# Expert weight prefetch deepened from four buffers to twelve, placed in SBUF left over from the earlier phases

A Trainium2 kernel in raw Bass, reviewed for correctness before it was run.

## The reference

~~~python
import numpy as np
import jax
import jax.numpy as jnp
def _softmax(x, axis=-1):
    return jax.nn.softmax(x, axis=axis)
def _gelu(x):
    return jax.nn.gelu(x, approximate=True)
def _silu(x):
    return jax.nn.silu(x)
def _sigmoid(x):
    return jax.nn.sigmoid(x)
def _layernorm(x, axis=-1, eps=1e-05):
    m = jnp.mean(x, axis=axis, keepdims=True)
    v = jnp.var(x, axis=axis, keepdims=True)
    return (x - m) / jnp.sqrt(v + eps)
def _scatter_add(tgt, idx, src, axis=0):
    return tgt.at[idx].add(src)
def _segment_sum(src, seg, n):
    return jax.ops.segment_sum(src, seg, n)
kernel_name = 'mk_adaln_ffn_d2_seqx_r8_b7771c'
def setup_inputs(seed: int=0):
    np.random.seed(seed)
    _w = jnp.asarray
    def _rec_inputs():
        import jax
        import jax.numpy as jnp
        _rk = jax.random.key(seed)
        x = -0.000125 + 0.9999 * jax.random.normal(jax.random.fold_in(_rk, 1), (64, 32, 256), jnp.float32)
        _lenS = 32 - jax.random.randint(jax.random.fold_in(_rk, 7), (64,), 0, max(1, 32 // 4) + 1, jnp.int32)
        _lenS2 = 32 - jax.random.randint(jax.random.fold_in(_rk, 8), (64,), 0, max(1, 32 // 4) + 1, jnp.int32)
        itok_B_0_7 = jax.random.randint(jax.random.fold_in(_rk, 11), (64,), 0, 8, jnp.int32)
        fside_8xS_0 = -0.00162727 + 0.0609077 * jax.random.normal(jax.random.fold_in(_rk, 12), (8, 32), jnp.float32)
        itok_B_0_15 = jax.random.randint(jax.random.fold_in(_rk, 13), (64,), 0, 16, jnp.int32)
        return (x, itok_B_0_7, fside_8xS_0, itok_B_0_15)
    x, itok_B_0_7, fside_8xS_0, itok_B_0_15 = _rec_inputs()
    def _L0_cond_setup():
        import jax, jax.numpy as jnp
        import numpy as np
        B, C, T = (64, 32, 256)
        D, N = (32, 8)
        key = jax.random.key(seed)
        k_x, k_s, k_w, k_b = jax.random.split(key, 4)
        scale = 1.0 / np.sqrt(C)
        x = jax.random.normal(k_x, (B, C, T), dtype=jnp.float32)
        subjects = jax.random.randint(k_s, (B,), 0, N, dtype=jnp.int64)
        weights = jax.random.normal(k_w, (N, C, D), dtype=jnp.float32) * scale
        bias = jax.random.normal(k_b, (N, D), dtype=jnp.float32) * scale
        return {'x': x, 'subjects': subjects, 'weights': weights, 'bias': bias}
    _L0_cond_all = _L0_cond_setup()
    _L0_cond_in = {k: v for k, v in _L0_cond_all.items() if k in ('weights',)}
    del _L0_cond_all
    def _L0_ffn_setup():
        import jax, jax.numpy as jnp
        import numpy as np
        B, S, D, K, R = (4, 256, 256, 8, 64)
        key = jax.random.key(seed)
        ks = jax.random.split(key, 7)
        x = jax.random.normal(ks[0], (B, S, D), dtype=jnp.float32)
        U = jax.random.normal(ks[1], (K, D, R), dtype=jnp.float32) * 0.02
        V = jax.random.normal(ks[2], (K, R, D), dtype=jnp.float32) * 0.02
        W1 = jax.random.normal(ks[3], (D, D), dtype=jnp.float32) * 0.02
        b1 = jnp.zeros((D,), dtype=jnp.float32)
        W2 = jax.random.normal(ks[4], (D, K), dtype=jnp.float32) * 0.02
        b2 = jnp.zeros((K,), dtype=jnp.float32)
        return {'x': x, 'U': U, 'V': V, 'W1': W1, 'b1': b1, 'W2': W2, 'b2': b2}
    _L0_ffn_all = _L0_ffn_setup()
    _L0_ffn_in = {k: v for k, v in _L0_ffn_all.items() if k in ('U', 'V', 'W1', 'b1', 'W2', 'b2')}
    del _L0_ffn_all
    def _L1_cond_setup():
        import jax, jax.numpy as jnp
        import numpy as np
        key = jax.random.key(seed)
        k1, k2, k3, k4 = jax.random.split(key, 4)
        B, S, IN, OUT, E = (64, 32, 256, 256, 16)
        bound = 1.0 / np.sqrt(IN)
        x = jax.random.normal(k1, (B, S, IN), dtype=jnp.float32)
        idx = jax.random.randint(k2, (B,), 0, E, dtype=jnp.int64)
        W = jax.random.uniform(k3, (E, IN, OUT), dtype=jnp.float32, minval=-bound, maxval=bound)
        b = jnp.full((E, OUT), 0.1, dtype=jnp.float32)
        return {'x': x, 'id': idx, 'W': W, 'b': b}
    _L1_cond_all = _L1_cond_setup()
    _L1_cond_in = {k: v for k, v in _L1_cond_all.items() if k in ('W', 'b')}
    del _L1_cond_all
    def _L1_ffn_setup():
        import jax, jax.numpy as jnp
        import numpy as np
        TOP_K = 6
        CAP_FACTOR = 2
        def _shared_swiglu(x, wg, wu, wd):
            return jax.nn.silu(x @ wg.T) * (x @ wu.T) @ wd.T
        key = jax.random.key(seed)
        ks = jax.random.split(key, 8)
        B, S, D, E, F, FS = (4, 256, 256, 64, 176, 352)
        scale = jnp.float32(0.02)
        return {'hidden_states': jax.random.normal(ks[0], (B, S, D), jnp.float32), 'gate_w': jax.random.normal(ks[1], (E, D), jnp.float32) * scale, 'w_gate': jax.random.normal(ks[2], (E, F, D), jnp.float32) * scale, 'w_up': jax.random.normal(ks[3], (E, F, D), jnp.float32) * scale, 'w_down': jax.random.normal(ks[4], (E, D, F), jnp.float32) * scale, 'sh_gate': jax.random.normal(ks[5], (FS, D), jnp.float32) * scale, 'sh_up': jax.random.normal(ks[6], (FS, D), jnp.float32) * scale, 'sh_down': jax.random.normal(ks[7], (D, FS), jnp.float32) * scale}
    _L1_ffn_all = _L1_ffn_setup()
    _L1_ffn_in = {k: v for k, v in _L1_ffn_all.items() if k in ('gate_w', 'w_gate', 'w_up', 'w_down', 'sh_gate', 'sh_up', 'sh_down')}
    del _L1_ffn_all
    return {'x': x, 'itok_B_0_7': itok_B_0_7, 'fside_8xS_0': fside_8xS_0, 'itok_B_0_15': itok_B_0_15, 'L0_cond_weights': _L0_cond_in['weights'], 'L0_ffn_U': _L0_ffn_in['U'], 'L0_ffn_V': _L0_ffn_in['V'], 'L0_ffn_W1': _L0_ffn_in['W1'], 'L0_ffn_b1': _L0_ffn_in['b1'], 'L0_ffn_W2': _L0_ffn_in['W2'], 'L0_ffn_b2': _L0_ffn_in['b2'], 'L1_cond_W': _L1_cond_in['W'], 'L1_cond_b': _L1_cond_in['b'], 'L1_ffn_gate_w': _L1_ffn_in['gate_w'], 'L1_ffn_w_gate': _L1_ffn_in['w_gate'], 'L1_ffn_w_up': _L1_ffn_in['w_up'], 'L1_ffn_w_down': _L1_ffn_in['w_down'], 'L1_ffn_sh_gate': _L1_ffn_in['sh_gate'], 'L1_ffn_sh_up': _L1_ffn_in['sh_up'], 'L1_ffn_sh_down': _L1_ffn_in['sh_down']}
def reference(x, itok_B_0_7, fside_8xS_0, itok_B_0_15, L0_cond_weights, L0_ffn_U, L0_ffn_V, L0_ffn_W1, L0_ffn_b1, L0_ffn_W2, L0_ffn_b2, L1_cond_W, L1_cond_b, L1_ffn_gate_w, L1_ffn_w_gate, L1_ffn_w_up, L1_ffn_w_down, L1_ffn_sh_gate, L1_ffn_sh_up, L1_ffn_sh_down):
    import jax
    import jax.numpy as jnp
    def _L0_cond_ref(x, subjects, weights, bias):
        import jax, jax.numpy as jnp
        import numpy as np
        B, C, T = (64, 32, 256)
        D, N = (32, 8)
        w = weights[subjects]
        b = bias[subjects]
        out = jnp.einsum('bct,bcd->bdt', x, w)
        out = out + b[:, :, None]
        return out
    def _L0_ffn_ref(x, U, V, W1, b1, W2, b2):
        import jax, jax.numpy as jnp
        import numpy as np
        B, S, D, K, R = (4, 256, 256, 8, 64)
        h = jax.nn.relu(jnp.einsum('bsd,de->bse', x, W1) + b1)
        alpha = jax.nn.softmax(jnp.einsum('bse,ek->bsk', h, W2) + b2, axis=-1)
        vx = jnp.einsum('krd,bsd->bskr', V, x)
        uvx = jnp.einsum('kdr,bskr->bskd', U, vx)
        out = jnp.einsum('bsk,bskd->bsd', alpha, uvx)
        return out
    def _L1_cond_ref(x, id, W, b):
        import jax, jax.numpy as jnp
        import numpy as np
        Wg = W[id]
        bg = b[id]
        out = jnp.einsum('bsi,bio->bso', x, Wg) + bg[:, None, :]
        return out
    def _L1_ffn_ref(hidden_states, gate_w, w_gate, w_up, w_down, sh_gate, sh_up, sh_down):
        import jax, jax.numpy as jnp
        import numpy as np
        TOP_K = 6
        CAP_FACTOR = 2
        def _shared_swiglu(x, wg, wu, wd):
            return jax.nn.silu(x @ wg.T) * (x @ wu.T) @ wd.T
        B, S, D = hidden_states.shape
        E = gate_w.shape[0]
        x = hidden_states.reshape(-1, D)
        N = x.shape[0]
        A = N * TOP_K
        C = CAP_FACTOR * ((A + E - 1) // E)
        scores = jax.nn.softmax(x @ gate_w.T, axis=-1)
        topk_w, topk_idx = jax.lax.top_k(scores, TOP_K)
        topk_w = topk_w / (topk_w.sum(-1, keepdims=True) + 1e-20)
        flat_e = topk_idx.reshape(-1)
        flat_w = topk_w.reshape(-1)
        order = jnp.argsort(flat_e)
        se = flat_e[order]
        st = order // TOP_K
        sw = flat_w[order]
        counts = jnp.bincount(flat_e, length=E)
        offsets = jnp.cumsum(counts) - counts
        pos = jnp.arange(A) - offsets[se]
        valid = pos < C
        pos_c = jnp.minimum(pos, C - 1)
        buf = jnp.zeros((E, C, D), x.dtype).at[se, pos_c].add(jnp.where(valid[:, None], x[st], jnp.zeros((), x.dtype)))
        g = jnp.einsum('ecd,efd->ecf', buf, w_gate)
        u = jnp.einsum('ecd,efd->ecf', buf, w_up)
        eo = jnp.einsum('ecf,edf->ecd', jax.nn.silu(g) * u, w_down)
        gathered = eo[se, pos_c] * (sw * valid.astype(sw.dtype))[:, None]
        y = jnp.zeros_like(x).at[st].add(gathered).reshape(B, S, D)
        return y + _shared_swiglu(hidden_states, sh_gate, sh_up, sh_down)
    x = x + _L0_ffn_ref(_L0_cond_ref(x, itok_B_0_7, L0_cond_weights, fside_8xS_0), L0_ffn_U, L0_ffn_V, L0_ffn_W1, L0_ffn_b1, L0_ffn_W2, L0_ffn_b2)
    x = x + _L1_ffn_ref(_L1_cond_ref(x, itok_B_0_15, L1_cond_W, L1_cond_b), L1_ffn_gate_w, L1_ffn_w_gate, L1_ffn_w_up, L1_ffn_w_down, L1_ffn_sh_gate, L1_ffn_sh_up, L1_ffn_sh_down)
    return x
_drawn_inputs = setup_inputs
def setup_inputs(seed=0):
    import zlib
    import numpy as np
    out = dict(_drawn_inputs(seed))
    spreads = {'L0_ffn_b1': (0.0, 0.1), 'L0_ffn_b2': (0.0, 0.1), 'L1_cond_b': (0.10000000149011612, 0.2)}
    factors = {}
    for name, (base, spread) in spreads.items():
        noise = np.random.default_rng([zlib.crc32(name.encode()), seed]).standard_normal(out[name].shape)
        drawn = base * np.exp(spread * noise) if base else spread * noise
        out[name] = jnp.asarray(drawn.astype(out[name].dtype))
    for name, factor in factors.items():
        out[name] = (out[name] * factor).astype(out[name].dtype)
    return out
~~~

## The kernel before

This version passed the check below.

Parts that the change does not touch are left out, as marked.

~~~python
from contextlib import ExitStack
import concourse.bass as bass
from concourse import mybir
F32 = mybir.dt.float32
BF16 = mybir.dt.bfloat16
I32 = mybir.dt.int32
U32 = mybir.dt.uint32
ALU = mybir.AluOpType
ACT = mybir.ActivationFunctionType
AX = mybir.AxisListType
P = 128
B, S, D = 64, 32, 256
N = B * S
NS0, NS1 = 8, 16
K0, R0 = 8, 64
E, TOPK, F, FS = 64, 6, 176, 352
CAP = 2 * ((N * TOPK + E - 1) // E)
DC = D // P
G = 4
GT = N // G
TG = GT // P
TT = N // P
BG = B // G
BT = P // S
KR = K0 * R0
KC = KR // P
TJ = CAP // P
H = P // 2
SPACED = CAP + H
SLOTS = E * SPACED
RW = 272
TOK, WGT, EID = D, D + 1, D + 1 + TOPK
QP = 32
K3 = 3 * QP
SR = 8
UN = 16
FR, FT = P, F - P
CU = 64
WROW = DC * (FR + CU + FT + FR) + D
SCH = [(0, P), (P, P), (2 * P, FS - 2 * P)]
UE = 4
UL = 16
ULP = 8
AHEAD = 5
SIZES = [n * H for n in range(1, CAP // H + 1)]
SIZE, UNUSED, LANDED = range(3)
READ = 4
assert TJ * P == CAP and G * GT == N
def program(nc, x, xT, idq0, idb0, idb1, w0, fs0, W1, b1, W2, b2, VT, UT, cW, cb, gT, wblk, wdt, sgu, sd, out):
    ctx = ExitStack()
    with ctx:
        def sb(name, shape, dt=F32):
            return ctx.enter_context(nc.sbuf_tensor(name, shape, dt))
        def sem(name):
            return ctx.enter_context(nc.semaphore(name))
        slots_d = nc.dram_tensor("slot_rows", [SLOTS, RW], F32).ap()
        acc = [nc.dram_tensor(f"acc{j}", [N, D], F32).ap() for j in range(2)]
        ident = sb("ident", [P, P])
        identb = sb("identb", [P, P], BF16)
        tri = sb("tri", [P, P], BF16)
        onesb = sb("onesb", [P, P], BF16)
        sel = sb("sel", [3 * K0, KR], BF16)
        iota64 = sb("iota64", [P, E])
# ... lines 64 to 80 left out
        maskq = sb("maskq", [P, NS0, TT], U32)
        bd = sb("bd", [P, TT, P])
        fs_s = sb("fs_s", [NS0, S])
        fs3 = sb("fs3", [K3, S], BF16)
        fsr = sb("fsr", [NS0, S])
        bias0 = sb("bias0", [K3, B, S], BF16)
        cTs = sb("cTs", [P, G, DC, GT])
        W1s = sb("W1s", [P, DC, D])
        b1s = sb("b1s", [P, DC])
        W2s = sb("W2s", [P, DC, K0])
        b2s = sb("b2s", [P, K0])
        VTs = sb("VTs", [P, DC, KR])
        UTs = sb("UTs", [P, KC, D])
        cbs = sb("cbs", [NS1, D])
        cbr = sb("cbr", [NS1, D])
# ... lines 96 to 103 left out
        xT_g = sb("xT_g", [P, DC, GT])
        h0T = sb("h0T", [P, DC, GT])
        hT = sb("hT", [P, DC, GT])
        lg = sb("lg", [P, TG, K0])
        lgm = sb("lgm", [P, TG])
# ... lines 109 to 111 left out
        alT = sb("alT", [3 * K0, GT], BF16)
        spread = sb("spread", [P, 2, GT])
        z = sb("z", [P, KC, GT])
        x1T = sb("x1T", [P, DC, GT])
        ctok = sb("ctok", [P, 2, TG, RW])
        Ls = sb("Ls", [P, TG, E])
        Lm = sb("Lm", [P, TG, E])
        v8 = sb("v8", [P, TG, 8])
        i8 = sb("i8", [P, TG, 8], U32)
        i8f = sb("i8f", [P, TG, 8])
        v8m = sb("v8m", [P, TG, 8])
        zs = sb("zs", [P, TG])
        s6 = sb("s6", [P, TG])
        OH = sb("OH", [P, TOPK, TG * E])
        M = sb("M", [P, TG * E], BF16)
        mc = sb("mc", [P, TG + 1, E], BF16)
        sa = sb("sa", [P, TG * E])
        sc = sb("sc", [P, TG * E])
        slf = sb("slf", [P, TOPK, TG])
        sli = sb("sli", [P, 2, TOPK, TG], I32)
        sil = sb("sil", [P, len(SCH), GT])
        hs = sb("hs", [P, len(SCH), GT])
        wall = hs[:, 0, 0:NS0 * S].rearrange("p (n s) -> p n s", s=S)
        gath0 = sil[:, 0, 0:TT * S].rearrange("p (t s) -> p t s", s=S)
        wb2 = sb("wb2", [P, 2, WROW])
        wt4 = sb("wt4", [P, UE, D])
        wb = [wb2[:, 0, :], wb2[:, 1, :]] + [t[:, :, :].rearrange("p k n -> p (k n)")[:, 0:WROW] for t in (h0T, hT)]
        wt = [wt4[:, i, :] for i in range(UE)]
        facts = sb("facts", [P, 3, E], I32)
        unused = sb("unused", [P, E])
        tiles_f = sb("tiles_f", [P, E])
        seen = sb("seen", [P, E])
        fl = sb("fl", [P, E])
        onesf = sb("onesf", [P, E])
        last_wait = sb("last_wait", [P, 2], I32)
        more = sb("more", [P, len(SIZES) - 1, E])
        sids = sb("sids", [P, SR, TJ], I32)
        wcol = sb("wcol", [P, SR, TJ])
        wk = sb("wk", [P, TJ, TOPK])
        cw_flat = cw[:, :, :, :].rearrange("p s k n -> p (s k n)")
        xg = cw_flat[:, 0:UE * TJ * RW].rearrange("p (u j d) -> p u j d", j=TJ, d=RW)
        xgT2 = sb("xgT2", [P, 2, DC, CAP])
        xgT = [xgT2[:, 0, :, :], xgT2[:, 1, :, :]] + [t[:, 0:DC * CAP].rearrange("p (k n) -> p k n", n=CAP) for t in (
            x_g[:, :, :].rearrange("p t d -> p (t d)"), xT_g[:, :, :].rearrange("p k n -> p (k n)"))]
        sg = sb("sg", [P, 2, CAP])
        hh = sb("hh", [P, 2, 2, CAP])
        yo = [t[:, b * TJ * D:(b + 1) * TJ * D].rearrange("p (j d) -> p j d", d=D)
              for t in (sil[:, :, :].rearrange("p c n -> p (c n)"), OH[:, :, :].rearrange("p k n -> p (k n)")) for b in range(2)]
        yin = [cw_flat[:, h * TT * D:(h + 1) * TT * D].rearrange("p (t d) -> p t d", d=D) for h in (1, 0)]
        assert UE * TJ * RW <= TT * D
        bank = [ctx.enter_context(nc.psum_tensor(f"bank{i}", [P, 512], F32)) for i in range(8)]
        bankb = bank[1][:, :].bitcast(BF16)
        COND = [6, 7, 2, 3]
        GUB = [4, 0, 2]
        def gcol(b, k, lo, n):
            o = k * (FR + CU + FT + FR) + lo
            return wb[b][:, o:o + n]
        def g_first(b, k): return gcol(b, k, 0, FR)
        def rest(b, k): return gcol(b, k, FR, CU + FT)
        def u_first(b, k): return gcol(b, k, FR + CU + FT, FR)
        def down_first(b): return wb[b][:, WROW - D:WROW]
        s_tick = sem("tick")
        s_const = sem("consts_made")
# ... lines 175 to 181 left out
        s_xT = sem("xT_loaded")
        s_mix = sem("mixed_in_psum")
        s_h0 = sem("h0_ready")
        s_hp = sem("hidden_in_psum")
        s_h = sem("hidden_ready")
        s_vx = sem("vx_in_psum")
# ... lines 188 to 203 left out
        s_cb3 = sem("bias1_parts_made")
        s_cp = sem("cond_rows_in_psum")
        s_cta = sem("cond_rows_ready_scalar")
        s_ctv = sem("cond_rows_ready_vector")
        s_cTp = sem("condT_in_psum")
        s_cTa = sem("condT_ready_scalar")
        s_cTv = sem("condT_ready_vector")
        s_cv = sem("sums_chain")
        s_rp = sem("router_logits_in_psum")
        s_m8 = sem("router_shifted")
        s_m8e = sem("router_exp_out")
        s_M = sem("choice_mask_ready")
        s_rk = sem("rank_in_psum")
        s_rkr = sem("rank_read")
        s_pair = sem("slots_ready")
        s_scat = [sem(f"rows_dispatched{q}") for q in range(2)]
        s_v = sem("vector_chain")
        s_sh = sem("shared_in_psum")
        s_sil = sem("shared_silu_ready")
        s_hs = sem("shared_hidden_ready")
        s_sdp = sem("shared_down_in_psum")
        s_sb = sem("shared_added")
        s_flags = sem("flags_ready")
        s_land = sem("rows_landed")
        s_fl = sem("flags_chain")
        s_wb = [sem(f"expert_weights_loaded{i}") for i in range(UE)]
        s_ids2 = sem("slot_ids_copied")
        s_wk = sem("slot_weights_masked")
        s_xg = [sem(f"expert_rows_loaded{i}") for i in range(UE)]
        s_xp = sem("tokensT_in_psum")
        s_xs = sem("tokensT_ready_scalar")
        s_xv = sem("tokensT_ready_vector")
        s_gu = sem("gate_up_in_psum")
        s_sg = sem("silu_ready")
        s_hh = sem("expert_hidden_ready")
        s_dp = sem("down_in_psum")
        s_ys = sem("rows_ready_scalar")
        s_yv = sem("rows_ready_vector")
        s_acc = [sem(f"rows_added{j}") for j in range(2)]
        s_yin = [[sem(f"sums{j}_loaded{q}") for q in range(G)] for j in range(2)]
        s_wz = sem("short_weights_padded")
        s_fin = sem("output_ready")
        s_out = sem("output_stored")
        def by_pieces(eng, size, work, done):
            with eng.If(size > 1):
                work(0, P)
                with eng.If(size > 2):
# ... lines 251 to 267 left out
        def notes(eng, ul=E):
            known = {}
            def get(what, e, u):
                lead = u % READ
                if (what, u - lead) not in known:
                    for old in [k for k in known if k[0] == what and k[1] < u - 3 * READ]:
                        del known[old]
                    known[what, u - lead] = nc.values_load_multi_w_load_instructions(
                        facts[0:1, what, bass.ds(e - lead, READ)], engines=[eng.engine],
                        skip_runtime_bounds_check_because="a count of conditions, or a row number clamped to the table by the minimum with CAP")[1]
                return known[what, u - lead][lead]
            def start(e, u):
                if u == (E - ul if isinstance(e, int) else 0) or u % ul == 0:
                    known.clear()
            return get, start
        def all_steps(eng, step, ul=E):
            if ul == E:
                for e in range(E):
                    step(e, e, first=e == 0)
                return
            loops = E // ul - 1
            with eng.Fori(0, loops) as i:
                for u in range(ul):
                    step(i * ul + u, u)
            for e in range(loops * ul, E):
                step(e, e)
        def weights(eng, e, b):
            eng.dma_start(wb[b], wblk[bass.ds(e, 1), :, :].rearrange("a p n -> p (a n)")).then_inc(s_wb[b], 16)
            eng.dma_start(wt[b][0:FT], wdt[bass.ds(e, 1), :, :].rearrange("a p n -> p (a n)")).then_inc(s_wb[b], 16)
        block = ctx.enter_context(nc.Block())
        LAND0 = 6
        @block.sync
        def _(sp):
# ... lines 301 to 306 left out
            sp.dma_start(x_g[:, :, :], x[0:GT, :].rearrange("(t p) d -> p t d", p=P)).then_inc(s_x, 16)
            sp.dma_start(W1s[:, :, :], W1.rearrange("(k p) n -> p k n", p=P)).then_inc(s_w, 16)
            sp.dma_start(b1s[:, :], b1).then_inc(s_w, 16)
            sp.dma_start(W2s[:, :, :], W2.rearrange("(k p) n -> p k n", p=P)).then_inc(s_w, 16)
            sp.dma_start(b2s[:, :], b2.rearrange("(a n) -> a n", a=1).to_broadcast([P, K0])).then_inc(s_w, 16)
            sp.dma_start(VTs[:, :, :], VT.rearrange("(k p) n -> p k n", p=P)).then_inc(s_w, 16)
            sp.dma_start(xT_g[:, :, :], xT[:, 0:GT].rearrange("(k p) n -> p k n", p=P)).then_inc(s_xT, 16)
            sp.dma_start(UTs[:, :, :], UT.rearrange("(k p) n -> p k n", p=P)).then_inc(s_w, 16)
            sp.dma_start(cbs[:, :], cb).then_inc(s_w, 16)
            sp.dma_start(gTs[:, :, :], gT.rearrange("(k p) n -> p k n", p=P)).then_inc(s_w, 16)
# ... lines 317 to 327 left out
            for g in range(G - 1):
                sp.wait_ge(s_mix, 2 * g + 2)
                sp.dma_start(x_g[:, :, :], x[(g + 1) * GT:(g + 2) * GT, :].rearrange("(t p) d -> p t d", p=P)).then_inc(s_x, 16)
                sp.wait_ge(s_x1, 2 * g + 2)
                sp.dma_start(xT_g[:, :, :], xT[:, (g + 1) * GT:(g + 2) * GT].rearrange("(k p) n -> p k n", p=P)).then_inc(s_xT, 16)
                for t in range(TG):
                    sp.wait_ge(s_cp, TG * g + t + 1)
                    cond_weights(g + 1, t)
            sp.wait_ge(s_wz, 1)
            weights(sp, 0, 0)
            weights(sp, 1, 1)
            sp.wait_ge(s_up, DC * G)
            weights(sp, 2, 2)
            weights(sp, 3, 3)
            sp.wait_ge(s_const, 3)
            sp.wait_ge(s_flags, 2)
            get, start = notes(sp, UL)
            def fill(e, u):
                sp.dma_start(slots_d[bass.ds(get(UNUSED, e, u), H), :], blank[:, :]).then_inc(s_unused[u % UN], 16)
            for e in range(UE + 3 + AHEAD):
                fill(e, e)
            for q in range(2):
                sp.wait_ge(s_scat[q], 16 * TOPK * TG * G // 2)
            def loads(e, u):
                def load(j, rows):
                    sp.dma_start(xg[0:rows, u % UE, j, :], slots_d[bass.ds(e * SPACED + j * P, rows), :]).then_inc(s_xg[u % UE], 16)
                size = get(SIZE, e, u)
                sp.wait_ge(s_unused[u % UN], (16 // UN) * (e - u % UN + UN))
                sp.sem_inc(s_tick, 1)
                by_pieces(sp, size, load, s_xg[u % UE])
            def rows_free(e):
                sp.wait_ge(s_xp, 2 * e + 2)
                sp.wait_ge(s_ids2, 2 * e + 2)
                sp.sem_inc(s_tick, 1)
            for e in range(UE):
                loads(e, e)
            for e in range(3):
                rows_free(e)
                loads(e + UE, e + UE)
            def step(e, u):
                start(e, u)
                if not (isinstance(e, int) and e >= E - UE - 3):
                    if not (isinstance(e, int) and e >= E - UE - 3 - AHEAD):
                        fill(e + UE + 3 + AHEAD, u + UE + 3 + AHEAD)
                    rows_free(e + 3)
# ... lines 373 to 384 left out
        def _(pool):
# ... lines 386 to 410 left out
            pool.memset(zrow[:, :], 0.0).then_inc(s_const, 1)
            pool.memset(wt4[:, :, :], 0.0).then_inc(s_wz, 1)
            pool.memset(hh[:, :, :, :], 0.0).then_inc(s_hz, 1)
            pool.wait_ge(s_x1, 2)
            pool.wait_ge(s_const, 5)
# ... lines 416 to 418 left out
            for g in range(G):
                if g:
                    pool.wait_ge(s_scat[(g - 1) % 2], ((g - 1) // 2 + 1) * 16 * TOPK * TG)
                pool.wait_ge(s_pair, g + 1)
                for t in range(TG):
                    for k in range(TOPK):
# ... lines 425 to 429 left out
            def scatters(e, u):
                def scatter(j, rows):
# ... lines 432 to 437 left out
                    pool.indirect_dma_start(acc[u % 2], bass.IndirectOffsetOnAxis(sids[0:rows, u % SR, j:j + 1], 0),
                                            yo[u % UE][0:rows, j, :], None, bounds_check=N - 1, oob_is_err=False, compute_op=ALU.add).then_inc(s_acc[u % 2], 16)
                size, landed = get(SIZE, e, u), pool.value_load(facts[0:1, LANDED, bass.ds(e, 1)], min_val=16, max_val=16 * (TJ * E + TJ))
                pool.wait_ge(s_acc[u % 2], landed)
# ... lines 442 to 454 left out
        def _(act):
            act.sem_inc(s_ys, 1)
            def hidden(g):
                act.wait_ge(s_mix, 2 * g + 1)
                act.activation(h0T[:, 0, :], bank[0][:, :], ACT.Copy).then_inc(s_h0, 1)
                for c in range(DC):
                    act.wait_ge(s_hp, 2 * g + 1 + c)
                    act.activation(hT[:, c, :], bank[2 + c][:, :], ACT.Relu, bias=b1s[:, c:c + 1]).then_inc(s_h, 1)
            def group(g):
                act.wait_ge(s_e, g + 1)
# ... lines 465 to 467 left out
                for c in range(KC):
                    act.wait_ge(s_sp, KC * g + c + 1)
                    if c >= 2:
                        act.wait_ge(s_z, KC * g + c - 1)
                    act.activation(spread[:, c % 2, :], bank[2 + c % 2][:, :], ACT.Copy).then_inc(s_spr, 1)
                for h in range(2):
                    act.wait_ge(s_x1p, 2 * g + h + 1)
# ... lines 475 to 478 left out
                for t in (0, 2):
                    act.wait_ge(s_cp, TG * g + t + 1)
                    act.activation(ctok[:, g % 2, t, 0:D], bank[COND[t]][:, 0:D], ACT.Copy).then_inc(s_cta, 1)
                act.wait_ge(s_cTp, 2 * g + 1)
                act.activation(cTs[:, g, :, 0:2 * P], bank[0][:, :].rearrange("p (k n) -> p k n", n=2 * P), ACT.Copy).then_inc(s_cTa, 1)
                act.wait_ge(s_m8, g + 1)
                act.activation(Lm[:, :, :], Lm[:, :, :], ACT.Exp).then_inc(s_m8e, 1)
                act.activation(v8m[:, :, :], v8m[:, :, :], ACT.Exp).then_inc(s_m8e, 1)
                if g < G - 1:
                    hidden(g + 1)
            hidden(0)
            for g in range(G):
                group(g)
            for g in range(G):
                for c, (lo, n) in enumerate(SCH):
                    act.wait_ge(s_sh, len(SCH) * g + c + 1)
                    if g:
                        act.wait_ge(s_hs, len(SCH) * (g - 1) + c + 1)
                    act.activation(sil[0:n, c, :], bank[GUB[c]][0:n, :], ACT.Silu).then_inc(s_sil, 1)
            def tokens(e, u):
                act.wait_ge(s_xp, 2 * e + 1)
                act.activation(xgT[u % UE][:, 0, :], bank[0][:, 0:CAP], ACT.Copy).then_inc(s_xs, 1)
            def step(e, u, first=False):
                act.wait_ge(s_gu, 3 * e + 1)
                act.activation(sg[:, 0, :], bank[2][:, 0:CAP], ACT.Silu).then_inc(s_sg, 1)
                act.wait_ge(s_gu, 3 * e + 2)
                act.activation(sg[0:FT, 1, :], bank[4][0:FT, 0:CAP], ACT.Silu).then_inc(s_sg, 1)
                if not first:
                    rows_out(e - 1, u - 1)
                if not (isinstance(e, int) and e >= E - 2):
                    tokens(e + 2, u + 2)
                if not first and not (isinstance(e, int) and e - 1 >= E - UE):
                    weights(act, e - 1 + UE, (u - 1) % UE)
            def rows_out(e, u):
                act.wait_ge(s_ids2, 2 * e + 2)
                act.wait_ge(s_land, LAND0 + e - 1)
                for j in range(2):
                    act.wait_ge(s_dp, 2 * e + 1 + j)
                    act.activation(yo[u % UE][:, j, :], bank[5 + j][:, 0:D], ACT.Copy, scale=wcol[:, u % SR, j:j + 1]).then_inc(s_ys, 1)
            tokens(0, 0)
            tokens(1, 1)
            all_steps(act, step)
            rows_out(E - 1, E - 1)
        @block.vector
        def _(dve):
            v = nc.vector
            links = [0]
            def link(ins):
                links[0] += 1
                ins.then_inc(s_v, 1)
                dve.wait_ge(s_v, links[0])
            def mixed(g):
                dve.wait_ge(s_mix, 2 * g + 2)
                v.tensor_copy(h0T[:, 1, :], bank[1][:, :]).then_inc(s_h0, 1)
            dve.sem_inc(s_yv, 1)
            v.memset(mc[:, :, :], 0.0)
# ... lines 535 to 537 left out
            v.memset(cb3[:, :], 0.0)
            v.memset(bd[:, :, :], 0.0)
            dve.wait_ge(s_const, 1)
            v.tensor_copy(iota64[:, :], iota_i[:, :])
# ... lines 542 to 555 left out
            def mixing(lo, hi):
# ... lines 557 to 559 left out
                for q in range(BT):
                    last = v.tensor_copy(bd[q * S:(q + 1) * S, lo:hi, q * S:(q + 1) * S], gath0[q * S:(q + 1) * S, lo:hi, :])
                last.then_inc(s_dve0, 1)
            def biases(lo, hi):
# ... lines 564 to 593 left out
            def slots_of_choices(g):
                link(v.tensor_tensor(sc[:, :], sc[:, :], sa[:, :], ALU.add))
                link(v.tensor_tensor(OH[:, :, :], OH[:, :, :], sc[:, :].unsqueeze(1).to_broadcast([P, TOPK, TG * E]), ALU.mult))
                link(v.reduce_sum(slf[:, :, :], OH[:, :, :].rearrange("p k (t e) -> p k t e", e=E), AX.X))
                v.tensor_copy(sli[:, g % 2, :, :], slf[:, :, :]).then_inc(s_pair, 1)
            def group(g):
                last_group = g == G - 1
# ... lines 601 to 615 left out
                for c in range(KC):
                    dve.wait_ge(s_vx, KC * g + c + 1)
                    dve.wait_ge(s_spr, KC * g + c + 1)
                    v.tensor_tensor(z[:, c, :], spread[:, c % 2, :], bank[4 + c][:, :], ALU.mult).then_inc(s_z, 1)
                dve.wait_ge(s_xT, 16 * g + 16)
                for c in range(DC):
                    dve.wait_ge(s_up, DC * g + c + 1)
                    v.tensor_tensor(x1T[:, c, :], xT_g[:, c, :], bank[c][:, :], ALU.add).then_inc(s_x1, 1)
                if g:
                    slots_of_choices(g - 1)
                if g >= 2:
                    dve.wait_ge(s_scat[g % 2], (g // 2) * 16 * TOPK * TG)
                for t in (1, 3):
                    dve.wait_ge(s_cp, TG * g + t + 1)
                    v.tensor_copy(ctok[:, g % 2, t, 0:D], bank[COND[t]][:, 0:D]).then_inc(s_ctv, 1)
                v.tensor_copy(ctok[:, g % 2, :, TOK].bitcast(I32), tokid[:, g * TG:(g + 1) * TG])
# ... lines 632 to 644 left out
                link(v.tensor_copy(i8f[:, :, :], i8[:, :, :]))
                if not last_group:
                    mixed(g + 1)
                for k in range(TOPK):
# ... lines 649 to 662 left out
                dve.wait_ge(s_m8e, 2 * g + 2)
                link(v.reduce_sum(zs[:, :], Lm[:, :, :], AX.X))
                link(v.reciprocal(zs[:, :], zs[:, :]))
                link(v.tensor_tensor(v8m[:, :, :], v8m[:, :, :], zs[:, :].unsqueeze(2).to_broadcast([P, TG, 8]), ALU.mult))
# ... lines 667 to 674 left out
                dve.wait_ge(s_rk, g + 1)
                v.tensor_scalar(sa[:, :], bank[6][:, TG * E:2 * TG * E], float(CAP), float(SLOTS), ALU.is_ge, ALU.mult)
                v.tensor_tensor(sc[:, :].rearrange("p (t e) -> p t e", e=E), bank[6][:, TG * E:2 * TG * E].rearrange("p (t e) -> p t e", e=E),
                                e_off[:, :].unsqueeze(1).to_broadcast([P, TG, E]), ALU.add).then_inc(s_rkr, 1)
                if last_group:
# ... lines 680 to 684 left out
                if last_group:
                    slots_of_choices(g)
            for g in range(G):
                group(g)
            steps = [1]
            def flink(ins):
                steps[0] += 1
                ins.then_inc(s_fl, 1)
                dve.wait_ge(s_fl, steps[0])
            dve.wait_ge(s_fl, 1)
            with nc.allow_low_precision(reason="counts up to 5 are exact"):
                v.reduce_sum(facts[:, SIZE, :], more[:, :, :].rearrange("p i e -> p e i"), AX.X).then_inc(s_flags, 1)
            v.tensor_tensor(facts[:, UNUSED, :], unused[:, :], e_off[:, :], ALU.add).then_inc(s_flags, 1)
            flink(v.tensor_tensor(tiles_f[:, :], more[:, SIZES.index(P), :], more[:, SIZES.index(2 * P), :], ALU.add))
            flink(v.tensor_scalar(tiles_f[:, :], tiles_f[:, :], 1.0, None, ALU.add))
            for u in range(2):
                last = v.tensor_tensor_scan(seen[:, u:E:2], onesf[:, 0:E:2], tiles_f[:, u:E:2], 0.0, ALU.mult, ALU.add)
            flink(last)
            flink(v.tensor_tensor(fl[:, :], seen[:, :], tiles_f[:, :], ALU.subtract))
            v.tensor_scalar(facts[:, LANDED, :], fl[:, :], 16.0, 16.0, ALU.mult, ALU.add)
            v.tensor_scalar(last_wait[:, :], seen[:, E - 2:E], 16.0, 16.0, ALU.mult, ALU.add).then_inc(s_flags, 1)
            dve.wait_ge(s_base, 2 * G)
            shared_add(0)
            for g in range(1, G):
                for c in range(len(SCH)):
                    shared_hidden(g, c)
                shared_add(g)
            def tokens(e, u):
                dve.wait_ge(s_xp, 2 * e + 2)
                v.tensor_copy(xgT[u % UE][:, 1, :], bank[1][:, 0:CAP]).then_inc(s_xv, 1)
            def slots(e, u):
                if not (isinstance(e, int) and e < SR):
                    dve.wait_ge(s_land, LAND0 + e - 6)
                    dve.sem_inc(s_tick, 1)
                v.tensor_copy(sids[:, u % SR, :], xg[:, u % UE, :, TOK].bitcast(I32)).then_inc(s_ids2, 1)
                if u:
                    dve.wait_ge(s_ids2, 2 * e + 1)
                    dve.sem_inc(s_tick, 1)
                v.scalar_tensor_tensor(wk[:, :, :], xg[:, u % UE, :, EID:EID + TOPK], iota64[:, bass.ds(e, 1)],
                                       xg[:, u % UE, :, WGT:WGT + TOPK], ALU.is_equal, ALU.mult).then_inc(s_wk, 1)
                dve.wait_ge(s_wk, e + 1)
                dve.sem_inc(s_tick, 1)
                v.reduce_sum(wcol[:, u % SR, :], wk[:, :, :], AX.X).then_inc(s_ids2, 1)
            def rows_out(e, u):
# ... lines 729 to 731 left out
                v.tensor_scalar(yo[u % UE][:, 2, :], bank[7][:, 0:D], wcol[:, u % SR, 2:3], None, ALU.mult).then_inc(s_yv, 1)
            def step(e, u, first=False):
                dve.wait_ge(s_gu, 3 * e + 2)
                dve.wait_ge(s_sg, 2 * e + 2)
                v.tensor_tensor(hh[0:FT, u % 2, 1, :], sg[0:FT, 1, :], bank[4][CU:CU + FT, 0:CAP], ALU.mult).then_inc(s_hh, 1)
                dve.wait_ge(s_gu, 3 * e + 3)
                v.tensor_tensor(hh[:, u % 2, 0, :], sg[:, 0, :], bank[3][:, 0:CAP], ALU.mult).then_inc(s_hh, 1)
                if not first:
                    rows_out(e - 1, u - 1)
                if not (isinstance(e, int) and e >= E - 2):
                    tokens(e + 2, u + 2)
                    slots(e + 2, u + 2)
# ... lines 744 to 758 left out
        def _(pe):
            mm, tr = nc.tensor.matmul, nc.tensor.transpose
            pe.wait_ge(s_bias0, 1)
            pe.wait_ge(s_dve0, 1)
# ... lines 763 to 767 left out
            def mix(g):
                pe.wait_ge(s_x, 16 * g + 16)
                for c in range(DC):
                    mm(bank[c][:, :], onesb[0:K3, :], bias0[:, g * BG:(g + 1) * BG, :].rearrange("p b s -> p (b s)"),
                       start=True, stop=False)
                    for t in range(TG):
                        last = mm(bank[c][:, t * P:(t + 1) * P], x_g[:, t, c * P:(c + 1) * P], bd[:, g * TG + t, :],
                                  start=False, stop=t == TG - 1)
                    last.then_inc(s_mix, 1)
                if g == 0:
                    pe.wait_ge(s_w, 16 * 8)
                pe.wait_ge(s_h0, 2 * g + 2)
                for o in range(DC):
                    for c in range(DC):
                        last = mm(bank[2 + o][:, :], W1s[:, c, o * P:(o + 1) * P], h0T[:, c, :], start=c == 0, stop=c == DC - 1)
                    last.then_inc(s_hp, 1)
                vx(0)
            def group(g):
# ... lines 786 to 802 left out
                def spread_alpha(c):
                    if c >= 2:
                        pe.wait_ge(s_spr, KC * g + c - 1)
                    mm(bank[2 + c % 2][:, :], sel[:, c * P:(c + 1) * P], alT[:, :], start=True, stop=True).then_inc(s_sp, 1)
                for c in range(3):
                    spread_alpha(c)
# ... lines 809 to 823 left out
                def cond(t):
# ... lines 825 to 828 left out
                    for c in range(DC):
                        for q in range(BT):
                            m = t * BT + q
                            last = mm(o[q * S:(q + 1) * S, 0:D], x1T[:, c, m * S:(m + 1) * S], cw[:, m, c, :],
                                      start=False, stop=c == DC - 1, tile_position=(0, q * S))
                    last.then_inc(s_cp, 1)
                def condT(t):
                    pe.wait_ge(s_ctv if t % 2 else s_cta, 2 * g + t // 2 + 1)
# ... lines 837 to 869 left out
                for t in range(TG):
                    mm(bank[6][:, o + t * E:o + (t + 1) * E], tri[:, :], M[:, t * E:(t + 1) * E], start=True, stop=False)
                    last = mm(bank[6][:, o + t * E:o + (t + 1) * E], onesb[:, :], mc[:, t, :], start=False, stop=True)
                if last_group:
                    last = mm(bank[6][:, 0:E], onesb[:, :], mc[:, TG, :], start=True, stop=True)
                last.then_inc(s_rk, 1)
            def shared_chunk(g, s_):
# ... lines 877 to 882 left out
                for a in range(2):
                    for c in range(DC):
                        last = mm(bank[GUB[s_] + a][0:n, :], sgus[:, c, a, lo:lo + n], cTs[:, g, c, :],
                                  start=c == 0, stop=c == DC - 1)
                last.then_inc(s_sh, 1)
            def shared_down(g):
                pe.wait_ge(s_hs, len(SCH) * (g + 1))
                for t in range(TG):
                    if t % 2 == 0 and g:
                        pe.wait_ge(s_sb, 2 * (g - 1) + t // 2 + 1)
                    if t == 2 and g == 0:
                        pe.wait_ge(s_fl, 1)
                    for s_, (lo, n) in enumerate(SCH):
                        last = mm(bank[7 - t // 2][:, (t % 2) * D:(t % 2 + 1) * D], hs[0:n, s_, t * P:(t + 1) * P], sds[0:n, s_, :],
                                  start=s_ == 0, stop=s_ == len(SCH) - 1)
                    if t % 2:
# ... lines 899 to 909 left out
                    shared_chunk(g + 1, 0)
                shared_down(g)
            get, start = notes(pe)
            def tokens(e, u):
                def turn(c, j):
                    return tr(bank[c][:, j * P:(j + 1) * P], xg[:, u % UE, j, c * P:(c + 1) * P], ident[:, :])
                size = get(SIZE, e, u)
                pe.wait_ge(s_xg[u % UE], (16 * TJ // UE) * (e - u % UE + UE))
                if u:
                    pe.wait_ge(s_xs, e)
                    pe.wait_ge(s_xv, e)
                pe.sem_inc(s_tick, 1)
                with pe.If(size > 3):
                    for c in range(DC):
                        turn(c, 2)
                with pe.Else():
                    pe.sem_inc(s_tick, 1)
                for c in range(DC):
                    turn(c, 0)
                    turn(c, 1).then_inc(s_xp, 1)
            def step(e, u, first=False):
                b = u % UE
                def gate_up(lo, hi, told):
                    for o, w, m in ((2, g_first, FR), (4, rest, CU + FT), (3, u_first, FR)):
                        for c in range(DC):
                            ins = mm(bank[o][0:m, lo:hi], w(b, c), xgT[u % UE][:, c, lo:hi], start=c == 0, stop=c == DC - 1)
                        if told:
                            ins.then_inc(s_gu, 1)
                start(e, u)
                size = get(SIZE, e, u)
                pe.wait_ge(s_wb[b], (32 // UE) * (e - b + UE))
                if isinstance(e, int) and e == E - 1:
                    pe.wait_ge(s_xs, e + 1)
                    pe.wait_ge(s_xv, e + 1)
                if not first:
                    pe.wait_ge(s_hh, 2 * e)
                pe.sem_inc(s_tick, 1)
                with pe.If(size > 3):
                    gate_up(2 * P, CAP, False)
                with pe.Else():
                    pe.sem_inc(s_tick, 1)
                with pe.If(size > 2):
                    gate_up(0, 2 * P, True)
                with pe.Else():
                    gate_up(0, P + H, True)
                if not first:
                    down(e - 1, u - 1)
                if not (isinstance(e, int) and e >= E - 2):
                    tokens(e + 2, u + 2)
            def down(e, u):
                def tile(j):
                    o = bank[5 + j][:, 0:D]
                    mm(o, hh[:, u % 2, 0, j * P:(j + 1) * P], down_first(u % UE), start=True, stop=False)
                    return mm(o, hh[:, u % 2, 1, j * P:(j + 1) * P], wt[u % UE], start=False, stop=True)
                size = get(SIZE, e, u)
                if u == E - 1:
                    pe.wait_ge(s_hh, 2 * e + 2)
                pe.wait_ge(s_ys, 2 * e + 1)
                pe.wait_ge(s_yv, e + 1)
                pe.sem_inc(s_tick, 1)
                tile(0).then_inc(s_dp, 1)
                with pe.If(size > 3):
                    tile(2)
                with pe.Else():
                    pe.sem_inc(s_tick, 1)
                tile(1).then_inc(s_dp, 1)
            pe.wait_ge(s_flags, 2)
            pe.sem_inc(s_tick, 1)
            tokens(0, 0)
            tokens(1, 1)
            pe.wait_ge(s_sb, 2 * G)
            all_steps(pe, step)
            down(E - 1, E - 1)
IN = ["x", "xT", "idq0", "idb0", "idb1", "w0", "fs0", "W1", "b1", "W2", "b2", "VT", "UT", "cW", "cb", "gT", "wblk", "wdt", "sgu", "sd"]
def kernel(x, itok_B_0_7, fside_8xS_0, itok_B_0_15, L0_cond_weights, L0_ffn_U, L0_ffn_V, L0_ffn_W1, L0_ffn_b1,
# ... lines 985 to 991 left out
    def packed(w_gate, w_up, w_down):
        g = np.asarray(w_gate).transpose(0, 2, 1).reshape(E, DC, P, F).transpose(0, 2, 1, 3)
        u = np.asarray(w_up).transpose(0, 2, 1).reshape(E, DC, P, F).transpose(0, 2, 1, 3)
        gap = np.zeros((E, P, DC, CU - FT), g.dtype)
        gu = np.concatenate([g, gap, u[..., FR:], u[..., :FR]], axis=3).reshape(E, P, WROW - D)
        d = np.asarray(w_down).transpose(0, 2, 1)
        return np.concatenate([gu, d[:, :FR]], axis=2), d[:, FR:]
    wblk, wdt = packed(L1_ffn_w_gate, L1_ffn_w_up, L1_ffn_w_down)
    arrays = {
# ... lines 1001 to 1012 left out
    }
    nc = bacc.Bacc("TRN2", target_bir_lowering=False, num_devices=1)
    aps = []
    for name in IN:
        a = np.ascontiguousarray(arrays[name])
        arrays[name] = a
        aps.append(nc.dram_tensor(f"in_{name}", a.shape, mybir.dt.from_np(a.dtype), kind="ExternalInput").ap())
    out = nc.dram_tensor("out_y", (N, D), F32, kind="ExternalOutput").ap()
# ... lines 1021 to 1024 left out
~~~

## The change

The expert loop should no longer wait for weight loads, so the ring of expert weight buffers grows from `UE` = 4 to `NW` = 12. The eight new wide buffers lie over tensors that the first layer and the router have finished with, and the eight new short buffers lie over `W1s`, `Ls`, `Lm`, `sa`, `sc` and a small new tensor. The vector engine zeroes the short buffers once, so that rows past `FT` add nothing. The sync queue then loads experts 4 to 11 ahead of the loop, and the scalar queue refills each buffer twelve experts ahead.

~~~diff
--- before.py
+++ after.py
@@ -38,8 +38,9 @@
 CU = 64
 WROW = DC * (FR + CU + FT + FR) + D
 SCH = [(0, P), (P, P), (2 * P, FS - 2 * P)]
 UE = 4
+NW = 12
 UL = 16
 ULP = 8
 AHEAD = 5
 SIZES = [n * H for n in range(1, CAP // H + 1)]
@@ -134,10 +135,13 @@
         wall = hs[:, 0, 0:NS0 * S].rearrange("p (n s) -> p n s", s=S)
         gath0 = sil[:, 0, 0:TT * S].rearrange("p (t s) -> p t s", s=S)
         wb2 = sb("wb2", [P, 2, WROW])
         wt4 = sb("wt4", [P, UE, D])
-        wb = [wb2[:, 0, :], wb2[:, 1, :]] + [t[:, :, :].rearrange("p k n -> p (k n)")[:, 0:WROW] for t in (h0T, hT)]
-        wt = [wt4[:, i, :] for i in range(UE)]
+        wt_more = sb("wt_more", [P, 2, D])
+        flat = [t[:, :, :].rearrange("p k n -> p (k n)") for t in (h0T, hT, VTs, UTs, x1T, spread, bd, z)]
+        wb = [wb2[:, 0, :], wb2[:, 1, :]] + [t[:, 0:WROW] for t in flat] + [t[:, t.shape[1] // 2:t.shape[1] // 2 + WROW] for t in flat[-2:]]
+        wt_later = [W1s[:, 0, :], W1s[:, 1, :]] + [t[:, :, :].rearrange("p t e -> p (t e)") for t in (Ls, Lm)] + [sa[:, :], sc[:, :], wt_more[:, 0, :], wt_more[:, 1, :]]
+        wt = [wt4[:, i, :] for i in range(UE)] + wt_later
         facts = sb("facts", [P, 3, E], I32)
         unused = sb("unused", [P, E])
         tiles_f = sb("tiles_f", [P, E])
         seen = sb("seen", [P, E])
@@ -225,9 +229,9 @@
         s_sb = sem("shared_added")
         s_flags = sem("flags_ready")
         s_land = sem("rows_landed")
         s_fl = sem("flags_chain")
-        s_wb = [sem(f"expert_weights_loaded{i}") for i in range(UE)]
+        s_wb = [sem(f"expert_weights_loaded{i}") for i in range(NW)]
         s_ids2 = sem("slot_ids_copied")
         s_wk = sem("slot_weights_masked")
         s_xg = [sem(f"expert_rows_loaded{i}") for i in range(UE)]
         s_xp = sem("tokensT_in_psum")
@@ -345,8 +349,13 @@
             def fill(e, u):
                 sp.dma_start(slots_d[bass.ds(get(UNUSED, e, u), H), :], blank[:, :]).then_inc(s_unused[u % UN], 16)
             for e in range(UE + 3 + AHEAD):
                 fill(e, e)
+            sp.wait_ge(s_wz, 2)
+            sp.wait_ge(s_mix, DC * G)
+            sp.wait_ge(s_cp, TG * G)
+            for e in range(UE, NW):
+                weights(sp, e, e)
             for q in range(2):
                 sp.wait_ge(s_scat[q], 16 * TOPK * TG * G // 2)
             def loads(e, u):
                 def load(j, rows):
@@ -506,10 +515,10 @@
                 if not first:
                     rows_out(e - 1, u - 1)
                 if not (isinstance(e, int) and e >= E - 2):
                     tokens(e + 2, u + 2)
-                if not first and not (isinstance(e, int) and e - 1 >= E - UE):
-                    weights(act, e - 1 + UE, (u - 1) % UE)
+                if not first and e - 1 < E - NW:
+                    weights(act, e - 1 + NW, (u - 1) % NW)
             def rows_out(e, u):
                 act.wait_ge(s_ids2, 2 * e + 2)
                 act.wait_ge(s_land, LAND0 + e - 1)
                 for j in range(2):
@@ -702,8 +711,13 @@
             flink(last)
             flink(v.tensor_tensor(fl[:, :], seen[:, :], tiles_f[:, :], ALU.subtract))
             v.tensor_scalar(facts[:, LANDED, :], fl[:, :], 16.0, 16.0, ALU.mult, ALU.add)
             v.tensor_scalar(last_wait[:, :], seen[:, E - 2:E], 16.0, 16.0, ALU.mult, ALU.add).then_inc(s_flags, 1)
+            dve.wait_ge(s_hp, DC * G)
+            dve.wait_ge(s_pair, G)
+            for t in wt_later:
+                last = v.memset(t, 0.0)
+            last.then_inc(s_wz, 1)
             dve.wait_ge(s_base, 2 * G)
             shared_add(0)
             for g in range(1, G):
                 for c in range(len(SCH)):
@@ -927,18 +941,18 @@
                 for c in range(DC):
                     turn(c, 0)
                     turn(c, 1).then_inc(s_xp, 1)
             def step(e, u, first=False):
-                b = u % UE
+                b = u % NW
                 def gate_up(lo, hi, told):
                     for o, w, m in ((2, g_first, FR), (4, rest, CU + FT), (3, u_first, FR)):
                         for c in range(DC):
                             ins = mm(bank[o][0:m, lo:hi], w(b, c), xgT[u % UE][:, c, lo:hi], start=c == 0, stop=c == DC - 1)
                         if told:
                             ins.then_inc(s_gu, 1)
                 start(e, u)
                 size = get(SIZE, e, u)
-                pe.wait_ge(s_wb[b], (32 // UE) * (e - b + UE))
+                pe.wait_ge(s_wb[b], 32 * (e // NW + 1))
                 if isinstance(e, int) and e == E - 1:
                     pe.wait_ge(s_xs, e + 1)
                     pe.wait_ge(s_xv, e + 1)
                 if not first:
@@ -958,10 +972,10 @@
                     tokens(e + 2, u + 2)
             def down(e, u):
                 def tile(j):
                     o = bank[5 + j][:, 0:D]
-                    mm(o, hh[:, u % 2, 0, j * P:(j + 1) * P], down_first(u % UE), start=True, stop=False)
-                    return mm(o, hh[:, u % 2, 1, j * P:(j + 1) * P], wt[u % UE], start=False, stop=True)
+                    mm(o, hh[:, u % 2, 0, j * P:(j + 1) * P], down_first(u % NW), start=True, stop=False)
+                    return mm(o, hh[:, u % 2, 1, j * P:(j + 1) * P], wt[u % NW], start=False, stop=True)
                 size = get(SIZE, e, u)
                 if u == E - 1:
                     pe.wait_ge(s_hh, 2 * e + 2)
                 pe.wait_ge(s_ys, 2 * e + 1)
~~~

## The check

The check is the build for the chip, then a run in the instruction-level simulator with its race detector on. The run must end, and the outputs must be finite and agree with the reference within bounds. The ways it can end:

A. it passes
B. a data race: two accesses to the same memory (SBUF, PSUM or DRAM) that nothing orders, a PSUM bank conflict among them
C. a semaphore race: a wait that different increments can meet, or an increment or clear that is not ordered with a wait and can change what the wait sees
D. deadlock or hang: instructions wait on each other for ever, whether the build finds the cycle, the simulator stops, or the run times out
E. NaN or inf turns up in an output or on the way
F. wrong values: finite, but they differ from the reference by more than the check allows
G. a read of memory that was never written or still holds another tile's data, or an access out of bounds
H. the build refuses the kernel: no space, an operand or instruction that the hardware rules do not allow, or a check of the builder such as low-precision accumulation
I. the chip stops the program with an error

## The review, before the run

**Shapes.** `WROW` = 2·(128+64+48+128)+256 = 992.
- `h0T`, `hT`, `VTs`, `UTs`, `x1T` and `spread` each hold 1024 columns. `bd` and `z` hold 2048, so their halves start at 0 and 1024 and end at 992 and 2016 without overlap.
- `wb` has 2+8+2 = 12 entries and `wt` has 4+8 = 12. Every short entry is [128, 256] fp32.

**Wide buffers against their old users.**
- `bd` is read by `mix`, covered by `sp.wait_ge(s_mix, DC * G)` (8 increments).
- `x1T` is read by `cond`, covered by `sp.wait_ge(s_cp, TG * G)` (16 increments).
- `VTs`, `UTs`, `z` and `spread` are covered by the older `sp.wait_ge(s_up, DC * G)`.
- `s_wz` reaching 2 also follows the last `s_pair`. That needs the last rank matmul, so PE reads made earlier in group 3 are covered too.

**Short buffers.**
- `W1s` is read only by the hidden matmuls. `dve.wait_ge(s_hp, DC * G)` precedes the memsets.
- `Ls`, `Lm`, `sa` and `sc` finish their work before `dve.wait_ge(s_pair, G)`. The scalar engine's Exp on `Lm` is ordered by the `s_m8e` wait.
- All 128 rows are zeroed and later loads write only `wt[b][0:FT]`, so the padding stays zero. `last.then_inc(s_wz, 1)` covers the whole loop because the vector engine finishes in order, as the `bd` copies already rely on.

**Ring counts.**
- Each expert adds 32 to `s_wb[e % 12]`, and PE waits for `32 * (e // NW + 1)`. For e = 63, b = 3, the users are 3, 15, 27, 39, 51 and 63: six loads, 192, and the wait is 192.
- Sync loads 0 to 11. Scalar loads e−1+12 while e−1 < 52, which gives 12 to 63, each exactly once.
- Both loops use `ul=E`, so `e` is an integer and `//` and `<` are plain Python.

**Refill while in use.** Scalar issues `weights(act, e - 1 + NW, ...)` after `rows_out(e - 1, ...)`, which waits for `s_dp` ≥ 2e. `down(e-1)` is then finished, and so is `gate_up(e-1)`. PE has already taken the earlier `s_wb` wait, so increments of two generations cannot mix.

**Deadlock.** Sync now waits for the vector engine's memsets. Those need only `s_hp`, `s_pair` and the earlier flag chain, none of which depends on what sync issues afterwards. The expert loop starts later.

**Space and semaphores.** `wt_more` costs 2 KiB per partition. The tensors shown sum to about 140 KB, and the unseen ones may add some 70 KB. The Trainium skill's SBUF page gives about 208 KiB usable, so this should fit. Eight more semaphores leave the total below the 256 on the core, of which some are reserved.

**Least trusted place.** `s_wz` now has two producers: the pool engine's memset of `wt4` and the vector engine's last memset. Sync still has `sp.wait_ge(s_wz, 1)` before `weights(sp, 0, 0)`. That wait means "`wt4` is zeroed" only if the pool increment always comes first.

No visible wait puts sync's first wait before the vector increment. The order rests on a chain: pool memset, then pool's scatters in program order, then `dve.wait_ge(s_scat[g % 2], ...)` from group 2, then the last `s_pair`. In time the gap is very large.

The weak link is the step from the pool memset to a later DMA issued by pool. Pool waits on its own `s_const` but never on `s_wz` or, in the lines shown, `s_hz`. The Trainium skill's GPSIMD page says consecutive Pool instructions are no barrier between its cores. A detector that does not credit pool program order would say that either increment can meet the wait for 1. The other counters with waits at intermediate values, `s_wb` apart, appear to have one producing engine each. `s_h0` has two but is awaited only at full pairs. A separate semaphore would remove the doubt.

**Numerics.** The matmuls, operands and order of accumulation are the same. Nothing new can become non-finite.

Chances: A 0.48, B 0.06, C 0.34, D 0.02, E 0.01, F 0.02, G 0.02, H 0.05, I 0.00.

Forecast: A

## The result

The version failed with a semaphore race.

~~~text
SemaphoreRace: DVE (I-6588) increments semaphore 212:short_weights_padded from 1 to 2 and is not ordered after SP (I-996)'s wait for it >= 1, which can be met by Pool (I-3399) (incremented it to 1) and also by this update: on hardware the wait may pass after either.
~~~

## The repair

A later version passed the same check. Against the failing version:

~~~diff
--- before.py
+++ after.py
@@ -240,18 +240,19 @@
         s_gu = sem("gate_up_in_psum")
         s_sg = sem("silu_ready")
         s_hh = sem("expert_hidden_ready")
         s_dp = sem("down_in_psum")
         s_ys = sem("rows_ready_scalar")
         s_yv = sem("rows_ready_vector")
         s_acc = [sem(f"rows_added{j}") for j in range(2)]
         s_yin = [[sem(f"sums{j}_loaded{q}") for q in range(G)] for j in range(2)]
         s_wz = sem("short_weights_padded")
+        s_wz2 = sem("later_short_weights_padded")
         s_fin = sem("output_ready")
         s_out = sem("output_stored")
         def by_pieces(eng, size, work, done):
             with eng.If(size > 1):
                 work(0, P)
                 with eng.If(size > 2):
                     work(1, P)
                     with eng.If(size > 3):
                         with eng.If(size > 4):
@@ -344,19 +345,19 @@
             weights(sp, 2, 2)
             weights(sp, 3, 3)
             sp.wait_ge(s_const, 3)
             sp.wait_ge(s_flags, 2)
             get, start = notes(sp, UL)
             def fill(e, u):
                 sp.dma_start(slots_d[bass.ds(get(UNUSED, e, u), H), :], blank[:, :]).then_inc(s_unused[u % UN], 16)
             for e in range(UE + 3 + AHEAD):
                 fill(e, e)
-            sp.wait_ge(s_wz, 2)
+            sp.wait_ge(s_wz2, 1)
             sp.wait_ge(s_mix, DC * G)
             sp.wait_ge(s_cp, TG * G)
             for e in range(UE, NW):
                 weights(sp, e, e)
             for q in range(2):
                 sp.wait_ge(s_scat[q], 16 * TOPK * TG * G // 2)
             def loads(e, u):
                 def load(j, rows):
                     sp.dma_start(xg[0:rows, u % UE, j, :], slots_d[bass.ds(e * SPACED + j * P, rows), :]).then_inc(s_xg[u % UE], 16)
@@ -710,19 +711,19 @@
                 last = v.tensor_tensor_scan(seen[:, u:E:2], onesf[:, 0:E:2], tiles_f[:, u:E:2], 0.0, ALU.mult, ALU.add)
             flink(last)
             flink(v.tensor_tensor(fl[:, :], seen[:, :], tiles_f[:, :], ALU.subtract))
             v.tensor_scalar(facts[:, LANDED, :], fl[:, :], 16.0, 16.0, ALU.mult, ALU.add)
             v.tensor_scalar(last_wait[:, :], seen[:, E - 2:E], 16.0, 16.0, ALU.mult, ALU.add).then_inc(s_flags, 1)
             dve.wait_ge(s_hp, DC * G)
             dve.wait_ge(s_pair, G)
             for t in wt_later:
                 last = v.memset(t, 0.0)
-            last.then_inc(s_wz, 1)
+            last.then_inc(s_wz2, 1)
             dve.wait_ge(s_base, 2 * G)
             shared_add(0)
             for g in range(1, G):
                 for c in range(len(SCH)):
                     shared_hidden(g, c)
                 shared_add(g)
             def tokens(e, u):
                 dve.wait_ge(s_xp, 2 * e + 2)
                 v.tensor_copy(xgT[u % UE][:, 1, :], bank[1][:, 0:CAP]).then_inc(s_xv, 1)
~~~

## Which parts matter

Each of these was run through the same check:

- only the part of the repair at lines 249 to 249 (from `s_fin = sem("output_ready")`) of the failing version: failed with a semaphore race, as before
- the repair without its part at lines 353 to 353 (from `sp.wait_ge(s_wz, 2)`) of the failing version: deadlocked ("DeadlockException: Deadlock detected! / simulate(): machine quiescent with 15 timeline(s) still parked — deadlock: /   core 0 I-1096: parked on SemWait { wait: SyncWait { sync_type: semaphore, id: 212, ant_name: Some("short_weights_padded"), wait_mode: sem_ge_imm, wait_value: Some(2), wait_reg: None }, receive_overhead_ns: 0 }")
- the repair without its part at lines 719 to 719 (from `last.then_inc(s_wz, 1)`) of the failing version: failed with a semaphore race, as before

## Why

**Where the fault lies.** The change gives `s_wz` a second producer and leaves the old wait for 1 in place.

- Pool increments it once: `pool.memset(wt4[:, :, :], 0.0).then_inc(s_wz, 1)`.
- The vector engine now increments it once more: `last.then_inc(s_wz, 1)`, after the memsets of `wt_later`.
- Sync waits for it twice: `sp.wait_ge(s_wz, 1)` before `weights(sp, 0, 0)`, and the new `sp.wait_ge(s_wz, 2)` before the loads of experts 4 to 11.

The wait for 1 is meant to say that `wt4` is zeroed. A semaphore counts and does not record who counted. With two producers, the value 1 can also mean that `wt_later` is zeroed while `wt4` is not. The wait for 2 needs both increments and has no such ambiguity.

**How the message comes about.** In the simulated run Pool raised semaphore 212 to 1, and the vector engine then raised it from 1 to 2. The tool found the vector update not ordered after sync's wait for 1.

The printed code agrees. Before its memsets the vector engine waits on `s_hp`, `s_pair` and earlier group semaphores. The sync loads that feed those groups (`x_g`, `xT_g`, the condition weights) all stand before `sp.wait_ge(s_wz, 1)` in sync's program. Of what sync issues after that wait, nothing printed is awaited by the vector engine before its increment. In the old version Pool was the only producer, so no other update could meet that wait.

**The repair.** It gives the vector engine's increment a semaphore of its own, in three parts.

- The declaration of `s_wz2` alone changed nothing: the run failed with a semaphore race, as before.
- Without the change of `sp.wait_ge(s_wz, 2)` to `sp.wait_ge(s_wz2, 1)`, the run deadlocked. Sync waits for 2 on semaphore 212, which now receives only Pool's single increment.
- Without the change of `last.then_inc(s_wz, 1)` to `last.then_inc(s_wz2, 1)`, the semaphore race came back. In that variant nothing waits for `s_wz` to reach 2, so the second wait is not the cause. The vector increment beside sync's wait for 1 is enough.

Moving the increment therefore removes the race. Moving the wait is what keeps sync from hanging once the increment has moved. The declaration only supplies the name.

This cures the ambiguity and does not merely hide it. Each of the two semaphores has one producer and one meaning, and both protections remain: loads 0 to 3 follow Pool's memset, and loads 4 to 11 follow the vector memsets. The deeper ring, the aliased buffers and the refill counts are untouched by the repair, and they passed with it.

**What is not settled.** A chain does lead from Pool to the vector engine. Pool's scatters follow its memset in program order, and group 2 of the vector engine waits on `s_scat`. The runs do not show why this was not enough. The tool may not take Pool's program order as proof that the memset has completed, or it may give no credit to an order between producers on different engines. For the same reason it is open whether a `dve.wait_ge(s_wz, 1)` before the memsets would also have passed (not run).

## On a chip

Harm on a chip would need the vector increment to arrive before Pool's memset of `wt4` completes; sync would then load weights that the memset could still overwrite with zeros. The code makes that very unlikely, since the vector increment follows four groups of work and scatters that Pool issues after the memset. The Trainium skill's GPSIMD page says that consecutive Pool instructions are not a barrier between its cores, so program order alone is no strict proof; no chip run is shown.

## The review in hindsight

The review found the exact place and gave C 0.34, yet forecast A. It even wrote the tool's finding: "No visible wait puts sync's first wait before the vector increment."

What it then let outweigh that finding follows: "The order rests on a chain", closed with "In time the gap is very large." Elapsed time orders nothing for a race detector. The chain's first link, from Pool's memset to Pool's later scatters, was one the review itself called weak. The review named a detector that would not credit that link, yet its forecast of A leaned on one that does. No line in view closes it: neither Pool nor the vector engine is seen waiting on `s_wz`.

The kernel's own habit was a further sign. In several places where two engines share a job, each has its own semaphore: `s_cta` and `s_ctv`, `s_xs` and `s_xv`, `s_ys` and `s_yv`. Two shared ones differ from `s_wz`: `s_h0` is awaited only at full pairs, and each refill that increments `s_wb` follows PE's earlier wait on it by way of `s_dp`. The review noted that the other counters with intermediate waits, `s_wb` apart, seemed to have one producer each, and that "A separate semaphore would remove the doubt", which is the repair. The checks of the ring counts, the refill order and the aliased buffers were consistent with the repaired version passing.

## What to carry to other kernels

When a change adds an increment to an existing semaphore, list every wait on it and ask of each value whether a different set of increments could reach it. A wait below the full total is in danger once a second engine increments the same semaphore. Look for a wait that orders the new increment after the old wait, and do not let a long gap in time stand in for one. A new semaphore is the plain cure, but its increment and its wait must move together: here, moving only the increment deadlocked, and moving only the wait still raced.
